# Chunked state-space mixer with grouped norm, output projection and LoRA-adapted dense layer

A Trainium2 kernel in raw Bass, and a series of changes to it. Each change is traced through the code, then its result is given.

The kernel walks 64 units, 8 groups of 8, and each engine runs its own unrolled copy of that loop. PE projects the inputs and forms the diagonal, carry and output products. ScalarE does the activations and the high parts of split operands. Vector does the convolution taps, the state chain and the sums into `y`, and Pool gates `y` and forms low parts. One `y` buffer serves all units, while `y_high`, `y_low`, `out_high` and `out_low` are rings of 4 slots. Within the loop over the units only semaphore counts order the engines, and Vector also waits on its own counts where one of its instructions depends on another.

## The inputs

The reference program's inputs, by name, type and shape:

~~~text
L0_attn_x: float32 [2, 512, 512]
L0_attn_in_proj_w: float32 [18560, 512]
L0_attn_conv_w: float32 [10240, 1, 4]
L0_attn_conv_b: float32 [10240]
L0_attn_dt_bias: float32 [128]
L0_attn_A_log: float32 [128]
L0_attn_D: float32 [128]
L0_attn_norm_w: float32 [8192]
L0_attn_out_proj_w: float32 [512, 8192]
L0_ffn_W: float32 [512, 512]
L0_ffn_b: float32 [512]
L0_ffn_A: float32 [16, 16, 512]
L0_ffn_B: float32 [16, 512, 16]
L0_ffn_probs: float32 [16]
~~~

## The kernel

This version passes the check below. Parts that the changes do not touch are left out, as marked.

~~~python
from contextlib import ExitStack
import numpy as np
import concourse.bass as bass
from concourse import mybir
F32 = mybir.dt.float32
F32R = mybir.dt.float32r
ALU = mybir.AluOpType
ACT = mybir.ActivationFunctionType
BATCH, SEQ, HID = 2, 512, 512
HEADS, HEAD_DIM, STATE, GROUPS, TAPS = 128, 64, 128, 8, 4
INTER = HEADS * HEAD_DIM
P = 128
CHUNKS = SEQ // P
LATER = CHUNKS - 1
KT = HID // P
UNITS = INTER // GROUPS // P
PAIR = P // HEAD_DIM
GH = HEADS // GROUPS
HALF = UNITS // 2
ALL = GROUPS * UNITS
GROUP_TILES = 2 + 2 * UNITS
NEXT_B, NEXT_C = 12, 15
TILES = 2 + GROUPS * GROUP_TILES - 2
NORM_EPS = 1e-5
DT_MAX = 100.0
RAW, SPLIT, RING = 3, 3, 4
PRELOADED = RAW + SPLIT
TABLE_STORES = 16 * 2
DMA_SCRATCH = 8192
def reached(eng, semaphore, value):
    if not isinstance(value, int) or value > 0:
        eng.wait_ge(semaphore, value)
def over_groups(eng, body):
    for g in range(GROUPS):
        body(g, g == GROUPS - 1)
def unit(g, last, j):
    if j < 0:
        return None if isinstance(g, int) and g == 0 else (g - 1, j + UNITS, UNITS * g + j)
    if j < UNITS:
        return g, j, UNITS * g + j
    return None if last else (g + 1, j - UNITS, UNITS * g + j)
def place(g, q):
    if q < UNITS - 2 or isinstance(g, int) and g == GROUPS - 1:
        return 2 * q
    return 2 * q + 1 if q == UNITS - 2 else 2 * q + 2
def tile_number(g, at):
    return 2 + GROUP_TILES * g + at
def splits_of(g, last, j):
    ahead = unit(g, last, j + 2)
    first = {4: [(g, NEXT_B)], 5: [(g, NEXT_C)]}.get(j, []) if not last else []
    return first + ([(ahead[0], place(ahead[0], ahead[1]) + i) for i in range(2)] if ahead else [])
def emptied(k, c):
    return CHUNKS * (k - 2) + c + 1
def flushed(j):
    return [(j - 2 - j % 2 + i) % RING for i in range(2)]
def build(nc, x, w_in, w_dt, conv_bc, unit_cols, dt_bias, a_log, w_out, w_dense, lora_a, lora_b, probs,
          bias, out):
    scratch = lambda name, shape: nc.dram_tensor(name, shape, F32, kind="Internal").ap()
# ... lines 59 to 65 left out
    with ExitStack() as ctx:
        sb = lambda name, shape, dt=F32: ctx.enter_context(nc.sbuf_tensor(name, shape, dt))
        psum = lambda name, shape: ctx.enter_context(nc.psum_tensor(name, shape, F32))
# ... lines 69 to 80 left out
        sem = lambda name: ctx.enter_context(nc.semaphore(name))
# ... lines 82 to 93 left out
def prologue(nc, banks, x_high, x_low, mixed, ident, causal, eps_col, buffers, loads, counts, x_tokens, w_dt,
# ... lines 95 to 102 left out
    TB = BATCH * CHUNKS
    ER = lora_a.shape[0] // P
    TURNS = 4
    with ExitStack() as ctx:
        sb = lambda name, shape, dt=F32: ctx.enter_context(nc.sbuf_tensor(name, shape, dt))
        sem = lambda name: ctx.enter_context(nc.semaphore(name))
# ... lines 109 to 240 left out
            def project(t, b):
                to = (head_bank, g_bank, x_bank)[t][:, b]
                pe.wait_ge(w_low_ready, t + 1)
                for k in range(KT):
                    pe.matmul(to, w_high[:, t, k], x_high[:, b, k], start=(k == 0), stop=False)
                    pe.matmul(to, w_high[:, t, k], x_low[:, b, k], start=False, stop=False)
                    mm = pe.matmul(to, w_low[:, t, k], x_high[:, b, k], start=False, stop=(k == KT - 1))
                mm.then_inc(projected, 1)
# ... lines 249 to 275 left out
        def _(s):
            def std_of(tb):
                s.wait_ge(moments_ready, tb + 1)
                s.activation(std[:, tb:tb + 1], moments[:, tb, 1:2], ACT.Sqrt, bias=eps_col[:]).then_inc(std_ready, 1)
# ... lines 280 to 285 left out
            def exp_of(b):
                s.wait_ge(z_ready, b + 1)
                s.activation(small[:, b], z[:, b], ACT.Abs).then_inc(abs_ready, 1)
                s.wait_ge(abs_ready, b + 1)
                s.activation(small[:, b], small[:, b], ACT.Exp, scale=-1.0).then_inc(exp_ready, 1)
            def log_of(b):
                s.wait_ge(one_ready, b + 1)
                s.activation(logged[:, b], one_plus[:, b], ACT.Ln).then_inc(log_ready, 1)
            def inverse_of(b):
                s.wait_ge(log_ready, b + 1)
                s.activation(inverse[:, b], logged[:, b], ACT.Exp, scale=-1.0).then_inc(inverse_ready, 1)
# ... lines 297 to 316 left out
            def bc_tap0(t, src):
                s.wait_ge(projected, BATCH * (t + 1))
                s.activation(bc_conv[:, t], src, ACT.Identity, scale=tap_bc[:, t, TAPS - 1:TAPS],
                             bias=tap_bc[:, t, TAPS:TAPS + 1]).then_inc(bc_tap0_ready, 1)
            def high_part(t):
                s.wait_ge(raw_in[t % RAW], 32)
                s.wait_ge(projected, BATCH * (t + 1 - SPLIT))
                s.activation(w_high[:, t % SPLIT], raw[:, t % RAW], ACT.Copy).then_inc(w_high_ready, 1)
# ... lines 325 to 357 left out
            for k in range(KT):
                s.wait_ge(lora_product, k + 1)
                s.activation(dense[:, k], head_bank[:, k % 2], ACT.Copy).then_inc(lora_out, 1)
        @block.vector
        def _(v):
            def stats_of(tb):
                v.wait_ge(x_in[tb], 16)
                v.bn_stats(stats[:, tb], xt[:, tb]).then_inc(stats_ready, 1)
            def moments_of(tb):
                v.wait_ge(stats_ready, tb + 1)
                v.bn_aggr(moments[:, tb], stats[:, tb]).then_inc(moments_ready, 1)
            def rstd_of(tb):
                v.wait_ge(std_ready, tb + 1)
                v.reciprocal(rstd[:, tb:tb + 1], std[:, tb:tb + 1]).then_inc(rstd_ready, 1)
            def normed(tb):
# ... lines 373 to 376 left out
                v.tensor_scalar(xn[:, tb % 2], xt[:, tb], moments[:, tb, 0:1], rstd[:, tb:tb + 1],
                                ALU.subtract, ALU.mult).then_inc(xn_ready, 1)
            def low_of(tb):
                b, c = tb // CHUNKS, tb % CHUNKS
                at = slice(c * P, (c + 1) * P)
                v.wait_ge(high_ready, tb + 1)
                v.tensor_tensor(x_low[:, b, :, at], bank[tb % TURNS][:].rearrange("p (k t) -> p k t", k=KT),
                                x_high[:, b, :, at].bitcast(F32), ALU.subtract).then_inc(low_ready, 1)
            def z_of(b):
                v.wait_ge(dt_product, b + 1)
                v.tensor_scalar(z[:, b], bank[4 + b][:], dtb[:, 0:1], None, ALU.add).then_inc(z_ready, 1)
            def one_plus_of(b):
                v.wait_ge(exp_ready, b + 1)
                v.tensor_scalar(one_plus[:, b], small[:, b], 1.0, None, ALU.add).then_inc(one_ready, 1)
            def lost_of(b):
                v.wait_ge(one_ready, b + 1)
                v.scalar_tensor_tensor(out=lost[:, b], in0=one_plus[:, b], scalar=1.0, in1=small[:, b],
                                       op0=ALU.subtract, op1=ALU.subtract).then_inc(lost_ready, 1)
            def ratio_of(b):
                v.wait_ge(lost_ready, b + 1)
                v.wait_ge(inverse_ready, b + 1)
                v.tensor_tensor(lost[:, b], lost[:, b], inverse[:, b], ALU.mult).then_inc(ratio_ready, 1)
            def log1p_of(b):
                v.wait_ge(ratio_ready, b + 1)
                v.wait_ge(log_ready, b + 1)
                v.tensor_tensor(logged[:, b], logged[:, b], lost[:, b], ALU.subtract).then_inc(log1p_ready, 1)
            def softplus_of(b):
                v.wait_ge(z_ready, b + 1)
                v.wait_ge(log1p_ready, b + 1)
                v.scalar_tensor_tensor(out=dt[:, b], in0=z[:, b], scalar=0.0, in1=logged[:, b], op0=ALU.max,
                                       op1=ALU.add).then_inc(softplus_ready, 1)
            def clipped(b):
                v.wait_ge(softplus_ready, b + 1)
                v.tensor_scalar(dt[:, b], dt[:, b], DT_MAX, 0.0, ALU.min, ALU.max).then_inc(dt_ready, 1)
            def dta_of(b):
                v.wait_ge(dt_ready, b + 1)
                v.tensor_scalar(dta[:, b], dt[:, b], a_neg[:, 0:1], None, ALU.mult).then_inc(dta_ready, 1)
            def sums_of(b):
                v.wait_ge(dta_ready, b + 1)
# ... lines 416 to 420 left out
            def bc_tap(i, t, src):
# ... lines 422 to 425 left out
                v.scalar_tensor_tensor(out=bc_conv[:, t, :, i:], in0=src[:, :, 0:SEQ - i],
                                       scalar=tap_bc[:, t, TAPS - 1 - i:TAPS - i], in1=bc_conv[:, t, :, i:],
                                       op0=ALU.mult, op1=ALU.add)\
                 .then_inc(bc_tap_chain if i < TAPS - 1 else bc_conv_ready, 1)
            def tap(i):
                if i == 1:
                    v.wait_ge(tap0_ready, 1)
                else:
                    v.wait_ge(tap_chain, i - 1)
                v.scalar_tensor_tensor(out=hs[:, 0, :, i:], in0=x_bank[:, :, 0:SEQ - i],
                                       scalar=cols[:, 0, TAPS - 1 - i:TAPS - i], in1=hs[:, 0, :, i:],
                                       op0=ALU.mult, op1=ALU.add).then_inc(tap_chain if i < TAPS - 1 else conv_ready, 1)
            for tb in range(TB + 3):
                if tb < TB:
# ... lines 440 to 448 left out
                if tb == 5:
                    v.wait_ge(wdt_ready, 1)
                    v.tensor_tensor(wdt_low[:], wdt[:], wdt_high[:].bitcast(F32), ALU.subtract).then_inc(wdt_ready, 1)
            v.wait_ge(a_exp_ready, 1)
            v.tensor_scalar(a_neg[:], a_neg[:], -1.0, None, ALU.mult).then_inc(a_ready, 1)
            z_of(0)
            z_of(1)
# ... lines 456 to 478 left out
            v.wait_ge(causal_ready, 1)
def mixer(nc, banks, x_high, x_low, mixed, ident, causal, eps_col, buffers, loads, counts, w_in, conv_bc,
          unit_cols, w_out, bias, dense_dram, sums_dram, grown_dram, table_dram, chunk_dram, out_tokens):
    x_bank, g_bank, d_bank, heads = banks
    out_bank = [x_bank[:, 0], x_bank[:, 1], d_bank[:, 0], d_bank[:, 1]]
    head_bank = [heads[:, 0], heads[:, 1]]
    last_bank = head_bank + out_bank[0:2]
    raw, w_high, w_low, tap_bc, cols, bc_conv, hs, scores, grown_rows = buffers
    raw_in, tap_bc_in, cols_in, (sums_stored, grown_stored, tables_stored), dense_stored, sums_in, grown_in = loads
    (w_high_ready, w_low_ready, projected, bc_tap0_ready, bc_tap_chain, bc_conv_ready, tap0_ready, tap_chain,
     conv_ready) = counts
    TB = BATCH * CHUNKS
    DT, SUMS, DECAY = range(3)
    with ExitStack() as ctx:
        sb = lambda name, shape, dt=F32: ctx.enter_context(nc.sbuf_tensor(name, shape, dt))
        sem = lambda name: ctx.enter_context(nc.semaphore(name))
# ... lines 495 to 523 left out
                             "std_ready", "rstd_ready", "out_done", "added", "mixed_ready"))
        dense, dense_high, dense_low = x_high[:, 0].bitcast(F32), x_low[:, 0], x_high[:, 0]
        bias_row = bc_conv[:, 0, 0]
        xn = hs[:, 0]
        xt_high, xt_low = w_high, w_low
        xn_bank = [g_bank[:, 0], g_bank[:, 1]]
        product_bank = [d_bank[:, 0], d_bank[:, 1], heads[:, 0], heads[:, 1]]
        stats, moments = sb("stats2", [P, TB, 6]), sb("moments2", [P, TB, 2])
        std, rstd = sb("std2", [P, TB]), sb("rstd2", [P, TB])
        (dense_in, bias_in, mean_ready, ln_std_ready, ln_rstd_ready, xn_ready, xt_turned, xt_high_ready, xt_ready,
         product, biased, ready, stored) = (
            sem(n) for n in ("dense_in", "bias_in", "mean_ready", "ln_std_ready", "ln_rstd_ready", "xn_ready2",
                             "xt_turned", "xt_high_ready", "xt_ready",
                             "product", "biased", "result_ready", "stored2"))
        stats_link, dense_high_ready, dense_low_ready, last_high_ready, last_low_ready = (
            sem(n) for n in ("stats_link", "dense_high_ready", "dense_low_ready", "last_high_ready",
                             "last_low_ready"))
        block = ctx.enter_context(nc.Block())
        def bank_of(j, c):
            return last_bank[c] if j == UNITS + 1 else out_bank[c]
        def table_of(kind, b, q):
            return tables[:, b, q // HALF, kind, PAIR * (q % HALF):PAIR * (q % HALF + 1)]
        @block.sync
        def _(sp):
            def load_weight(g, at):
                n, slot = tile_number(g, at), (2 + at) % RAW
                sp.wait_ge(w_low_ready, n + 1 - RAW)
                sp.dma_start(raw[:, slot].rearrange("p k f -> p (k f)"), w_in[n]).then_inc(raw_in[slot], 16)
            def load_out(k, s):
                reached(sp, out_low_ready, k - 1)
                sp.dma_start(out_raw[:, s], w_out[k]).then_inc(out_raw_in[s], 16)
            def load_sums(k, s, b):
                reached(sp, diag_done, BATCH * (k - 2) + b + 1)
                sp.dma_start(scores[:, s, b].rearrange("p r c l -> p (r c l)"),
                             sums_dram[b * ALL + k].partition_broadcast(P)).then_inc(sums_in[s][b], 16)
            def load_grown(k, b):
                reached(sp, y_sum, BATCH * (k - 1) + b + 1)
# ... lines 561 to 576 left out
            def load_cols(g, half):
                reached(sp, y_low_ready, UNITS * (g - 1) + (half + 1) * HALF)
                sp.dma_start(cols[:, half * HALF:(half + 1) * HALF].rearrange("p q k -> p (q k)"),
                             unit_cols[2 * g + half]).then_inc(cols_in[half], 16)
# ... lines 581 to 630 left out
        def _(pe):
            def project(g, at, b, to):
                n, slot = tile_number(g, at), (2 + at) % SPLIT
                if b == 0:
                    pe.wait_ge(w_low_ready, n + 1)
                for k in range(KT):
                    pe.matmul(to, w_high[:, slot, k], x_high[:, b, k], start=(k == 0), stop=False)
                    pe.matmul(to, w_high[:, slot, k], x_low[:, b, k], start=False, stop=False)
                    mm = pe.matmul(to, w_low[:, slot, k], x_high[:, b, k], start=False, stop=(k == KT - 1))
                mm.then_inc(projected, 1)
# ... lines 641 to 646 left out
            def diagonal(k, s, b):
                if k == 0:
                    pe.wait_ge(b_tok_ready, 1)
                pe.wait_ge(scores_ready, BATCH * k + b + 1)
                pe.wait_ge(xdt_ready, BATCH * k + b + 1)
                for c in range(CHUNKS):
# ... lines 653 to 656 left out
            def carry(k, b):
                pe.wait_ge(state_ready, BATCH * k + b + 1)
                for c in range(LATER):
                    mm = pe.matmul(head_bank[b][:, c * P:(c + 1) * P], state[:, b, c].rearrange("p r d -> p (r d)"),
                                   c_feat[:, b, (c + 1) * P:(c + 2) * P], start=True, stop=True)
                mm.then_inc(carried, 1)
            def turn_hs(k, s, b):
# ... lines 664 to 667 left out
                mm.then_inc(turned, 1)
            def bc_of(b, to):
                for c in range(CHUNKS):
                    at = slice(c * P, (c + 1) * P)
                    mm = pe.matmul(to[:, b, at], bc_conv[:, 0, b, at], bc_conv[:, 1, b, at], start=True, stop=True)
                mm.then_inc(bc_product, 1)
            def turn_b(b, to):
                for c in range(LATER):
                    mm = pe.transpose(to[:, b, c * P:(c + 1) * P], bc_conv[:, 0, b, c * P:(c + 1) * P], ident[:])
                mm.then_inc(b_turned, 1)
            def turn_squares():
                for tb in range(TB):
                    b, at = tb // CHUNKS, slice(tb % CHUNKS * P, (tb % CHUNKS + 1) * P)
                    mm = pe.transpose(g_bank[:, b, at], square_sum[:, b, at], ident[:])
                mm.then_inc(squares_turned, 1)
            def out_part(j, c, i):
                b, q, at = j % 2, flushed(j)[i], slice(c * P, (c + 1) * P)
                to = bank_of(j, c)
                pe.matmul(to, y_high[:, q, b, at], out_high[:, q], start=(i == 0), stop=False)
                pe.matmul(to, y_high[:, q, b, at], out_low[:, q], start=False, stop=False)
                return pe.matmul(to, y_low[:, q, b, at], out_high[:, q], start=False, stop=(i == 1))
            def out_product(j, c):
                out_part(j, c, 0)
                out_part(j, c, 1).then_inc(out_done, 1)
            def turn_xn(tb):
                pe.wait_ge(xn_ready, tb + 1)
                if tb >= 2:
                    pe.wait_ge(xt_ready, tb - 1)
                for k in range(KT):
                    mm = pe.transpose(xn_bank[tb % 2][:, k * P:(k + 1) * P], xn[:, tb % 2, k * P:(k + 1) * P],
                                      ident[:])
                mm.then_inc(xt_turned, 1)
            def product_of(tb):
                to = product_bank[tb % len(product_bank)]
                pe.wait_ge(xt_ready, tb + 1)
                if tb == 0:
                    pe.wait_ge(dense_low_ready, KT)
                if tb in (2, 3):
                    pe.wait_ge(added, emptied(ALL + 1, tb - 2))
                if tb >= len(product_bank):
                    pe.wait_ge(ready, tb + 1 - len(product_bank))
                for k in range(KT):
                    high, low = xt_high[:, tb % SPLIT, k], xt_low[:, tb % SPLIT, k]
# ... lines 711 to 714 left out
            def later_outs(j, k):
                pe.wait_ge(skip_added, k + 1)
                for c in (2, 3):
                    out_product(j, c)
            def body(g, last):
                for j in range(UNITS):
# ... lines 721 to 726 left out
                    if ahead:
                        pe.wait_ge(conv_ready, k + 1)
                        for b in range(BATCH):
                            reached(pe, added, emptied(k - 1, b))
# ... lines 731 to 750 left out
                        if turn_over:
                            pe.wait_ge(bc_ready, g + 2)
                        for b in range(BATCH):
                            project(ahead[0], x_at + 1, b, g_bank[:, b])
                    if j == 0:
                        pe.wait_ge(c_ready, g + 1)
                    if not ahead:
                        pe.wait_ge(added, emptied(k - 1, 0))
                        out_product(j, 0)
                    for b in range(BATCH):
                        carry(k, b)
                    if k > 1 and ahead:
                        pe.wait_ge(y_low_ready, k - j % 2)
                        pe.wait_ge(out_low_ready, k - j % 2)
                        for c in (0, 1):
                            pe.wait_ge(conv_ready, k + 2)
                            out_product(j, c)
                    if not ahead:
                        pe.wait_ge(added, emptied(k - 1, 1))
                        out_product(j, 1)
                    if j in (4, 5) and not last:
                        pe.wait_ge(gate_ready, BATCH * (k + 2))
                        for b in range(BATCH):
                            project(g, (NEXT_B, NEXT_C)[j - 4], b, g_bank[:, b])
                    if ahead:
                        for b in range(BATCH):
# ... lines 777 to 795 left out
            turn_b(1, heads)
            pe.wait_ge(bc_silu, 2)
            for b in range(BATCH):
                bc_of(b, d_bank)
            over_groups(pe, body)
            later_outs(UNITS - 1, ALL - 1)
            pe.wait_ge(y_low_ready, ALL - 1)
            for c in range(CHUNKS):
                pe.wait_ge(added, emptied(ALL - 1, c))
                out_part(UNITS, c, 0)
            pe.wait_ge(carry_scaled, BATCH * ALL)
            for c in (0, 1):
                out_part(UNITS + 1, c, 0)
            pe.wait_ge(out_low_ready, ALL)
            pe.wait_ge(last_low_ready, 1)
            for c in range(CHUNKS):
                out_part(UNITS, c, 1).then_inc(out_done, 1)
            pe.wait_ge(last_low_ready, 2)
            for c in (0, 1):
                out_part(UNITS + 1, c, 1).then_inc(out_done, 1)
            pe.wait_ge(square_added, (UNITS - 1) * GROUPS)
            turn_squares()
            for c in (2, 3):
                pe.wait_ge(added, emptied(ALL, c - 2))
                out_product(UNITS + 1, c)
            turn_xn(0)
            turn_xn(1)
            product_of(0)
            for tb in range(2, TB):
                turn_xn(tb)
# ... lines 826 to 828 left out
        def _(s):
            def high_part(g, at):
                n, slot = tile_number(g, at), (2 + at) % SPLIT
                s.wait_ge(raw_in[slot], 16 * (n // RAW + 1) if isinstance(n, int) else
                          16 * (GROUP_TILES // RAW * g + (2 + at) // RAW + 1))
                reached(s, projected, BATCH * (n + 1 - SPLIT))
                s.activation(w_high[:, slot], raw[:, slot], ACT.Copy).then_inc(w_high_ready, 1)
            def differences(k, g, q, b):
                if q % HALF == 0:
# ... lines 838 to 845 left out
            def decays(k, q, b):
                s.wait_ge(relu_ready, BATCH * k + b + 1)
                s.activation(scores[:, q % 2, b], scores[:, q % 2, b], ACT.Exp, scale=-1.0).then_inc(exp_ready, 1)
            def tap0(g, q, k):
                if q % HALF == 0:
# ... lines 851 to 855 left out
            def bc_tap0(g, t):
                s.wait_ge(tap_bc_in, 16 * (g + 2))
                s.wait_ge(projected, BATCH * (tile_number(g, (NEXT_B, NEXT_C)[t]) + 1))
                s.activation(bc_conv[:, t], g_bank[:], ACT.Identity, scale=tap_bc[:, t, TAPS - 1:TAPS],
                             bias=tap_bc[:, t, TAPS:TAPS + 1]).then_inc(bc_tap0_ready, 1)
            def silu_hs(k, i):
                s.wait_ge(conv_ready, k + 1)
                s.activation(hs[:, i], hs[:, i], ACT.Silu).then_inc(hs_ready, 1)
            def silu_bc(g, t):
                s.wait_ge(bc_conv_ready, 2 * g + t + 1)
                s.activation(bc_conv[:, t], bc_conv[:, t], ACT.Silu).then_inc(bc_silu, 1)
            def silu_gate(g, q, k, b):
                s.wait_ge(projected, BATCH * tile_number(g, place(g, q) + 1) + b + 1)
                s.activation(gate[:, q % 2, b], g_bank[:, b], ACT.Silu).then_inc(gate_ready, 1)
            def keep_b(g, turned_b):
                s.wait_ge(b_turned, BATCH * (g + 1))
                reached(s, states_added, BATCH * UNITS * g)
                s.activation(b_tok[:].rearrange("p b c n -> p b (c n)"), turned_b[:, :, 0:LATER * P], ACT.Copy)\
                 .then_inc(b_tok_ready, 1)
            def keep_c(g):
                s.wait_ge(bc_silu, 2 * g + 2)
                reached(s, carried, BATCH * UNITS * g)
                s.activation(c_feat[:], bc_conv[:, 1], ACT.Copy).then_inc(c_ready, 1)
            def finish(g, q, k):
                s.wait_ge(y_ready, BATCH * (k + 1))
                reached(s, out_done, CHUNKS * (k - 2))
                s.activation(y_high[:, q % RING], y[:], ACT.Copy, scale=norm_col[:, q:q + 1]).then_inc(y_high_ready, 1)
                if q == 0:
                    reached(s, squares_turned, g)
                    s.activation(square_sum[:], y[:], ACT.Square).then_inc(squared, 1)
                else:
                    s.activation(gate[:, q % 2], y[:], ACT.Square).then_inc(squared, 1)
            def finish_last():
                q = UNITS - 1
                reached(s, out_done, CHUNKS * (ALL - 2))
                for b in range(BATCH):
                    s.wait_ge(y_ready, BATCH * (ALL - 1) + b + 1)
                    s.activation(y_high[:, q % RING, b], y[:, b], ACT.Copy, scale=norm_col[:, q:q + 1])\
                     .then_inc(last_high_ready, 1)
                s.activation(gate[:, q % 2], y[:], ACT.Square).then_inc(squared, 1)
            def group_std(done):
                s.wait_ge(var_done, done)
                reached(s, rstd_ready, done - 1)
                s.activation(g_std[:], squares[:], ACT.Sqrt, bias=eps_col[:], scale=1.0 / (INTER // GROUPS))\
                 .then_inc(std_ready, 1)
            def norm_std(pair):
                s.wait_ge(mean_ready, pair + 1)
                at = slice(2 * pair, 2 * pair + 2)
                s.activation(std[:, at], moments[:, at, 1], ACT.Sqrt, bias=eps_col[:]).then_inc(ln_std_ready, 1)
            def body(g, last):
                for j in range(UNITS + 1 if last else UNITS):
# ... lines 907 to 909 left out
                    if now and j == 0:
                        if g > 0:
                            keep_b(g, g_bank)
                        keep_c(g)
                    if j in (5, 6) and not last:
                        bc_tap0(g, j - 5)
                    if j == UNITS:
                        finish_last()
                    elif prev:
                        finish(*prev)
                    if now:
                        s.wait_ge(out_raw_in[j % 2], 16 * (HALF * g + j // 2 + 1))
                        reached(s, out_done, CHUNKS * (k - 2))
                        s.activation(out_high[:, j % RING], out_raw[:, j % 2], ACT.Copy).then_inc(out_high_ready, 1)
                    if j == 1 and g > 0:
                        group_std(g)
# ... lines 926 to 945 left out
                    if last and j == UNITS - 1:
                        s.wait_ge(dense_in, 16)
                        for i in range(KT):
                            s.activation(dense_high[:, i], dense[:, i], ACT.Copy).then_inc(dense_high_ready, 1)
            silu_bc(0, 0)
            silu_bc(0, 1)
# ... lines 952 to 975 left out
        def _(v):
            def tap(i, g, q, k):
                if i == 1:
                    v.wait_ge(tap0_ready, k + 1)
                else:
                    v.wait_ge(tap_chain, (TAPS - 2) * k + i - 1)
                v.scalar_tensor_tensor(out=hs[:, q % 2, :, i:], in0=x_bank[:, :, 0:SEQ - i],
                                       scalar=cols[:, q, TAPS - 1 - i:TAPS - i], in1=hs[:, q % 2, :, i:],
                                       op0=ALU.mult, op1=ALU.add).then_inc(tap_chain if i < TAPS - 1 else conv_ready, 1)
            def bc_tap(i, m, t):
                if i == 1:
# ... lines 987 to 989 left out
                v.scalar_tensor_tensor(out=bc_conv[:, t, :, i:], in0=g_bank[:, :, 0:SEQ - i],
                                       scalar=tap_bc[:, t, TAPS - 1 - i:TAPS - i], in1=bc_conv[:, t, :, i:],
                                       op0=ALU.mult, op1=ALU.add)\
                 .then_inc(bc_tap_chain if i < TAPS - 1 else bc_conv_ready, 1)
            def y_low_part(q, k):
                v.wait_ge(y_high_ready, k + 1)
                v.scalar_tensor_tensor(out=y_low[:, q % RING], in0=y[:], scalar=norm_col[:, q:q + 1],
                                       in1=y_high[:, q % RING].bitcast(F32), op0=ALU.mult, op1=ALU.subtract)\
                 .then_inc(y_low_ready, 1)
            def last_y_low(b):
                q = UNITS - 1
                v.wait_ge(last_high_ready, b + 1)
                v.scalar_tensor_tensor(out=y_low[:, q % RING, b], in0=y[:, b], scalar=norm_col[:, q:q + 1],
                                       in1=y_high[:, q % RING, b].bitcast(F32), op0=ALU.mult, op1=ALU.subtract)\
                 .then_inc(last_low_ready, 1)
            def score(g, q, k, b):
                if q == 0:
                    v.wait_ge(bc_ready, g + 1)
                v.wait_ge(exp_ready, BATCH * k + b + 1)
                at = scores[:, q % 2, b].rearrange("p r c l -> p r (c l)")
                v.tensor_tensor(at, at, bc[:, b].rearrange("p c l -> p (c l)").unsqueeze(1)
                                .to_broadcast([P, PAIR, SEQ]), ALU.mult).then_inc(scores_ready, 1)
            def carried_state(g, q, k, b):
                u = BATCH * k + b
# ... lines 1014 to 1016 left out
                reached(v, carried, u - 1)
                v.tensor_copy(state[:, b, 0].rearrange("p r d -> p (r d)"), head_bank[b][:, 0:P]).then_inc(state_link, 1)
                for c in range(1, LATER):
                    v.wait_ge(state_link, u * (LATER - 1) + c)
                    for r in range(PAIR):
                        at = c * P + r * HEAD_DIM
                        op = v.scalar_tensor_tensor(
                            out=state[:, b, c, r], in0=state[:, b, c - 1, r],
                            scalar=chunk_tab[:, b, PAIR * q + r, c:c + 1], in1=head_bank[b][:, at:at + HEAD_DIM],
                            op0=ALU.mult, op1=ALU.add)
                    op.then_inc(state_link if c < LATER - 1 else state_ready, 1)
            def carry_part(k, b):
                u = BATCH * k + b
                v.wait_ge(carried, u + 1)
                v.wait_ge(grown_in[b], 32 * (k + 1))
                rows = grown[:, b].rearrange("p c l -> p (c l)")
                v.tensor_tensor(rows, head_bank[b][:, 0:LATER * P], rows, ALU.mult).then_inc(carry_scaled, 1)
            def skip(q, k):
                v.wait_ge(diag_done, BATCH * (k + 1))
                reached(v, squared, k)
                v.scalar_tensor_tensor(out=y[:], in0=hs[:, q % 2], scalar=d_col[:, q:q + 1], in1=d_bank[:],
                                       op0=ALU.mult, op1=ALU.add).then_inc(skip_added, 1)
            def add_carry(k, b):
                u = BATCH * k + b
                v.wait_ge(carry_scaled, u + 1)
                v.wait_ge(skip_added, k + 1)
                v.tensor_tensor(y[:, b, P:], y[:, b, P:], grown[:, b].rearrange("p c l -> p (c l)"), ALU.add)\
                 .then_inc(y_sum, 1)
# ... lines 1045 to 1054 left out
            def keep_bc(g, src):
                v.wait_ge(bc_product, BATCH * (g + 1))
                reached(v, scores_ready, BATCH * UNITS * g)
                v.tensor_tensor(bc[:].rearrange("p b c l -> p (b c) l"),
                                src[:].rearrange("p b (c l) -> p (b c) l", c=CHUNKS),
                                causal[:].unsqueeze(1).to_broadcast([P, TB, P]), ALU.mult).then_inc(bc_ready, 1)
            def add_outs(g, j, cs):
                k, b = UNITS * g + j, j % 2
                for c in cs:
                    to = acc[:, CHUNKS * b + c]
                    v.wait_ge(out_done, CHUNKS * (k - 2) + c + 1)
                    if j % UNITS in (2, 3):
                        v.tensor_copy(to, bank_of(j, c)).then_inc(added, 1)
                    else:
                        v.wait_ge(added, emptied(k - 2, c))
                        v.tensor_tensor(to, bank_of(j, c), to, ALU.add).then_inc(added, 1)
            def normed_out(done, at):
                v.wait_ge(added, emptied(UNITS * done + at // CHUNKS, at % CHUNKS))
                v.scalar_tensor_tensor(out=mixed[:, at], in0=acc[:, at], scalar=g_rstd[:, at:at + 1],
                                       in1=mixed[:, at], op0=ALU.mult, op1=ALU.add).then_inc(mixed_ready, 1)
            def squares_of(done):
                v.wait_ge(squares_turned, done)
                reached(v, std_ready, done - 1)
                v.tensor_reduce(squares[:], g_bank[:].rearrange("p b (c l) -> p (b c) l", c=CHUNKS),
                                mybir.AxisListType.X, ALU.add).then_inc(var_done, 1)
            def group_rstd(done):
                v.wait_ge(std_ready, done)
                reached(v, mixed_ready, TB * (done - 1))
                v.reciprocal(g_rstd[:], g_std[:]).then_inc(rstd_ready, 1)
                v.wait_ge(rstd_ready, done)
            def norm_stats(pair):
                v.wait_ge(mixed_ready, TB * (GROUPS - 1) + 2 * (pair + 1))
                for tb in (2 * pair, 2 * pair + 1):
                    op = v.bn_stats(stats[:, tb], mixed[:, tb])
                op.then_inc(stats_link, 1)
            def norm_moments(pair):
                v.wait_ge(stats_link, pair + 1)
                for tb in (2 * pair, 2 * pair + 1):
                    op = v.bn_aggr(moments[:, tb], stats[:, tb])
                op.then_inc(mean_ready, 1)
            def norm_rstd(pair):
                at = slice(2 * pair, 2 * pair + 2)
                v.wait_ge(ln_std_ready, pair + 1)
                v.reciprocal(rstd[:, at], std[:, at]).then_inc(ln_rstd_ready, 1)
            def normed(tb):
# ... lines 1100 to 1103 left out
                v.tensor_scalar(xn[:, tb % 2], mixed[:, tb], moments[:, tb, 0:1], rstd[:, tb:tb + 1],
                                ALU.subtract, ALU.mult).then_inc(xn_ready, 1)
            def low_of(tb):
                v.wait_ge(xt_high_ready, tb + 1)
                v.tensor_tensor(xt_low[:, tb % SPLIT].rearrange("p k t -> p (k t)"), xn_bank[tb % 2],
                                xt_high[:, tb % SPLIT].rearrange("p k t -> p (k t)").bitcast(F32), ALU.subtract)\
                 .then_inc(xt_ready, 1)
            def result(tb):
                v.wait_ge(product, tb + 1)
                v.wait_ge(biased, tb + 1)
                v.tensor_tensor(mixed[:, tb], product_bank[tb % len(product_bank)], mixed[:, tb], ALU.add).then_inc(ready, 1)
            def body(g, last):
                for j in range(UNITS):
# ... lines 1117 to 1130 left out
                    if k > 2:
                        add_outs(g, j - 1, (3,))
                    if scores_here:
                        score(g, j, k, 1)
                    if j == UNITS - 1 and not last:
                        keep_bc(g + 1, g_bank)
                    if prev and ahead:
                        y_low_part(prev[1], prev[2])
                    if j == 1 and g > 0:
                        group_rstd(g)
                    if g > 0:
                        for at in {1: (0, 1), 2: (2, 3, 4), 3: (5, 6, 7)}.get(j, ()):
                            normed_out(g, at)
                    if ahead:
                        tap(1, *ahead)
                    for b in range(BATCH):
                        carried_state(*now, b)
                    if ahead:
                        tap(2, *ahead)
                        tap(3, *ahead)
                        skip(j, k)
                        for b in range(BATCH):
                            carry_part(k, b)
                        for b in range(BATCH):
                            add_carry(k, b)
                    else:
                        y_low_part(prev[1], prev[2])
                        v.wait_ge(y_low_ready, k)
                        skip(j, k)
                        for b in range(BATCH):
                            carry_part(k, b)
                            add_carry(k, b)
                    if k > 1:
                        add_outs(g, j, (0, 1))
                    if j in (4, 5) and not last:
                        for b in range(BATCH):
                            score(*ahead, b)
            keep_bc(0, d_bank)
            over_groups(v, body)
            add_outs(GROUPS - 1, UNITS - 1, (2, 3))
            for b in range(BATCH):
                last_y_low(b)
            add_outs(GROUPS - 1, UNITS, range(CHUNKS))
            squares_of(GROUPS)
            group_rstd(GROUPS)
            def summed(pair):
                for tb in (2 * pair, 2 * pair + 1):
                    normed_out(GROUPS, tb)
# ... lines 1179 to 1219 left out
        def _(pool):
            def low_part(g, at):
                n, slot = tile_number(g, at), (2 + at) % SPLIT
                pool.wait_ge(w_high_ready, n + 1)
                pool.tensor_tensor(w_low[:, slot], raw[:, slot], w_high[:, slot].bitcast(F32), ALU.subtract)\
                    .then_inc(w_low_ready, 1)
            def add_squares(g, q, k):
                pool.wait_ge(squared, k + 1)
                if q == 0:
                    return
                reached(pool, square_added, (UNITS - 1) * g + q - 1)
                pool.tensor_tensor(square_sum[:], square_sum[:], gate[:, q % 2], ALU.add).then_inc(square_added, 1)
            def gated(q, k, b):
                u = BATCH * k + b
                pool.wait_ge(y_sum, u + 1)
                pool.wait_ge(gate_ready, u + 1)
                pool.tensor_tensor(y[:, b], y[:, b], gate[:, q % 2, b], ALU.mult).then_inc(y_ready, 1)
            def decayed(q, k, b):
                u = BATCH * k + b
                pool.wait_ge(xdt_ready, u + 1)
                reached(pool, states_added, u - 1)
                col = table_of(DECAY, b, q)[:, :, 0:LATER].rearrange("p r c -> p c r")
                pool.tensor_tensor(xdecay[:, b], xdt[:, b, 0:LATER],
                                   col.unsqueeze(3).to_broadcast([P, LATER, PAIR, HEAD_DIM]), ALU.mult)\
                    .then_inc(xdecay_ready, 1)
            def body(g, last):
                for j in range(UNITS):
                    k = UNITS * g + j
                    prev = unit(g, last, j - 1)
                    splits = splits_of(g, last, j)
                    for b in range(BATCH):
                        decayed(j, k, b)
                    if last and j == UNITS - 1:
                        pool.wait_ge(scores_ready, BATCH * ALL)
                    for at in splits[:1]:
                        low_part(*at)
                    if prev:
                        add_squares(*prev)
                    pool.wait_ge(out_high_ready, k + 1)
                    pool.tensor_tensor(out_low[:, j % RING], out_raw[:, j % 2], out_high[:, j % RING].bitcast(F32),
                                       ALU.subtract).then_inc(out_low_ready, 1)
                    for at in splits[1:]:
                        low_part(*at)
# ... lines 1263 to 1267 left out
            for k in range(KT):
                pool.wait_ge(dense_high_ready, k + 1)
                pool.tensor_tensor(dense_low[:, k], dense[:, k], dense_high[:, k].bitcast(F32), ALU.subtract)\
                    .then_inc(dense_low_ready, 1)
            pool.wait_ge(bias_in, 16)
            for tb in range(TB):
                pool.wait_ge(xn_ready, tb + 1)
                pool.tensor_tensor(mixed[:, tb], mixed[:, tb], bias_row, ALU.add).then_inc(biased, 1)
def kernel(**inputs):
    from concourse import bacc
# ... lines 1278 to 1280 left out
    def tiles(w):
        return w.reshape(-1, P, KT, P).transpose(0, 3, 2, 1).reshape(-1, P, KT * P)
# ... lines 1283 to 1309 left out
    args = [nc.dram_tensor(k, v.shape, F32, kind="ExternalInput").ap() for k, v in arrays.items()]
    out = nc.dram_tensor("out", a["attn_x"].shape, F32, kind="ExternalOutput").ap()
# ... lines 1312 to 1315 left out
~~~

## The check

Each version is built for the chip and then run in the instruction-level simulator with its race detector on. The run must end, and the outputs must be finite and agree with the reference within bounds. A version can fail by a data race (a PSUM bank conflict among them), a semaphore race, a deadlock, NaN or inf, wrong values, a read of memory that it has not written, or a refusal by the build. The simulator fills memory that was never written with NaN and refuses most reads of bytes that still belong to an earlier tile.

## Change 1, to the kernel above

~~~diff
--- before.py
+++ after.py
@@ -1160,6 +1160,7 @@
                         for b in range(BATCH):
                             carry_part(k, b)
                             add_carry(k, b)
+                        y_low_part(prev[1], prev[2])
                     if k > 1:
                         add_outs(g, j, (0, 1))
                     if j in (4, 5) and not last:
~~~

The change adds a second call of `y_low_part(prev[1], prev[2])` for the last unit, placed after its `skip`, `carry_part` and `add_carry` calls. Two things are to be checked: whether `y` still holds the previous unit's finished values, with no other engine writing it, when the added call reads it, and whether each count awaited on `y_low_ready` still stands for the `y_low` slot its waiter reads.

At the last unit `k` is 63. `skip(j, k)` writes all of `y` with unit 63's sum, and each `add_carry` adds into `y[:, b, P:]`. The added call comes straight after `add_carry(k, 1)`. Its only wait is `y_high_ready` 63, which `finish` counts for unit 62 and which says nothing of unit 63. So `y` holds unit 63's sum instead of unit 62's values, and no count orders the read of `y[:, 1, P:]` behind the Vector write directly in front of it. The `y_sum` counts also free `gated` on Pool to write `y` during this read.

`y_low_ready` is 63 after the first call and 64 after the added one. PE reads slot 2 in `out_part(UNITS, c, 0)` after waiting for 63 and for `added` 245 upwards. Count 245 comes from `add_outs(g, j, (0, 1))`, queued behind the added call, so PE would multiply the rewritten, wrong slot.

That fault lies downstream. The unordered read of `y` is met first, as the added call issues.

Verdict: it fails with a data race.

Result: the version failed with a data race.

~~~text
RaceCondition: Single-core race (core 0)
READ(y) without proper synchronization with prior op WRITE(y) which is DVE instruction #1907, but this READ is only synchronized with DVE instructions through #1906.
Prior Instruction I-18770 : DVE TensorTensor wait:S[skip_added]>=64 out=[dt.float32@y_set+640:[[1024, 128], [1, 384]]] in=[dt.float32@y_set+640:[[1024, 128], [1, 384]], dt.float32@grown_rows_set+384:[[768, 128], [1, 384]]] op=AluOpType.add  update:S[y_sum]++1
[cut]
~~~

## Change 2, to the kernel above

~~~diff
--- before.py
+++ after.py
@@ -1154,12 +1154,11 @@
                         for b in range(BATCH):
                             add_carry(k, b)
                     else:
-                        y_low_part(prev[1], prev[2])
-                        v.wait_ge(y_low_ready, k)
                         skip(j, k)
                         for b in range(BATCH):
                             carry_part(k, b)
                             add_carry(k, b)
+                        y_low_part(prev[1], prev[2])
                     if k > 1:
                         add_outs(g, j, (0, 1))
                     if j in (4, 5) and not last:
~~~

The change moves the last unit's `y_low_part` from before `skip` to after the `add_carry` calls, and removes the Vector wait on `y_low_ready`. Two things are to be checked: whether `y` still holds the previous unit's gated values when `y_low_part` reads it, and whether the write of `y` by `gated` on the Pool engine is ordered against that read.

In the last unit `k` is 63, and the moved call needs the gated `y` of unit 62. `skip(j, k)` now comes first and writes all of `y`; then each `add_carry` adds `grown` into `y[:, b, P:]`. The wait in `y_low_part` is `y_high_ready` 63, counted by `finish` for unit 62. `add_carry(k, 1)` waited for `carry_scaled` 128, which orders Vector behind `carry_part(k, 1)`, but nothing covers the write by `add_carry` itself. The read of `y[:, 1, P:]` follows it unordered, and the Trainium skill's VectorE page says that the DRAIN does not make such a same-engine read after write safe. The data is also unit 63's, so `y_low` would be wrong.

`gated` for unit 63 waits for `y_sum` 127 and 128, counted by the two `add_carry` calls, and for `gate_ready`. It awaits nothing from `y_low_part`, so Pool's write races with the read too. The Vector pair is met no later than that: the two are neighbours in one queue, `gated` for batch 1 starts only after that same `add_carry` finishes, and `gated` for batch 0, even if earlier, races with this same read.

Verdict: it fails with a data race.

Result: the version failed with a data race.

~~~text
RaceCondition: Single-core race (core 0)
READ(y) without proper synchronization with prior op WRITE(y) which is DVE instruction #1906, but this READ is only synchronized with DVE instructions through #1905.
Prior Instruction I-18767 : DVE TensorTensor wait:S[skip_added]>=64 out=[dt.float32@y_set+640:[[1024, 128], [1, 384]]] in=[dt.float32@y_set+640:[[1024, 128], [1, 384]], dt.float32@grown_rows_set+384:[[768, 128], [1, 384]]] op=AluOpType.add  update:S[y_sum]++1
[cut]
~~~

## Change 3, to the kernel above

~~~diff
--- before.py
+++ after.py
@@ -1155,7 +1155,6 @@
                             add_carry(k, b)
                     else:
                         y_low_part(prev[1], prev[2])
-                        v.wait_ge(y_low_ready, k)
                         skip(j, k)
                         for b in range(BATCH):
                             carry_part(k, b)
~~~

The change removes the Vector engine's wait on `y_low_ready` between `y_low_part` and `skip` in the last unit. Two things are to be checked: whether the write of `y` by `skip` is still ordered after the read of `y` by `y_low_part`, and whether the waits left in `skip`, on `diag_done` and `squared`, cover every other engine's access to the old `y`.

At `k` 63, `y_low_part(prev[1], prev[2])` reads `y` for unit 62 and counts `y_low_ready` to 63. `skip` is now the next Vector instruction and overwrites all of `y`. Vector's last wait on its own work is in `carried_state` for batch 1: `v.wait_ge(state_link, u * (LATER - 1) + c)` with `u` 127 and `c` 2, which is 256. That covers the `c` 1 instructions. The two `c` 2 instructions and then `y_low_part` come after it, so no count ties the write of `y` to that read.

`skip` waits for `diag_done` 128, from PE, and `squared` 63, from ScalarE. `finish` for unit 62 reads `y` twice up to that `squared` count and began after `y_ready` 126, so ScalarE and Pool are covered. Neither count comes from `y_low_part`, and the write races with Vector's own read.

The Trainium skill's PSUM page calls the Vector queue strict FIFO, so on a chip the older read starts first; the check still asks for a count between the two.

Verdict: it fails with a data race.

Result: the version failed with a data race.

~~~text
RaceCondition: Single-core race (core 0)
WRITE(y) without proper synchronization with prior op READ(y) which is DVE instruction #1902, but this WRITE is only synchronized with DVE instructions through #1899.
Prior Instruction I-18754 : DVE TensorScalarPtr wait:S[y_high_ready]>=63 out=[dt.float32r@y_low_set+2048:[[4096, 128], [1, 1024]]] in=[dt.float32@y_set:[[1024, 128], [1, 1024]], dt.float32@cols_set+48:[[56, 128], [7, 1]], dt.float32@y_high_set+2048:[[4096, 128], [1, 1024]]] op0=AluOpType.mult reverse0=False op1=AluOpType.subtract reverse1=False apply_transpose=False is_tensor_scalar_addr=False is_scalar_tensor_tensor=True is_tensor_tensor_scan=False negate_second_output=False  update:S[y_low_ready]++1
[cut]
~~~

## Change 4, to the kernel above

~~~diff
--- before.py
+++ after.py
@@ -682,10 +682,9 @@
                 mm.then_inc(squares_turned, 1)
             def out_part(j, c, i):
                 b, q, at = j % 2, flushed(j)[i], slice(c * P, (c + 1) * P)
-                to = bank_of(j, c)
-                pe.matmul(to, y_high[:, q, b, at], out_high[:, q], start=(i == 0), stop=False)
-                pe.matmul(to, y_high[:, q, b, at], out_low[:, q], start=False, stop=False)
-                return pe.matmul(to, y_low[:, q, b, at], out_high[:, q], start=False, stop=(i == 1))
+                pe.matmul(out_bank[c], y_high[:, q, b, at], out_high[:, q], start=(i == 0), stop=False)
+                pe.matmul(out_bank[c], y_high[:, q, b, at], out_low[:, q], start=False, stop=False)
+                return pe.matmul(out_bank[c], y_low[:, q, b, at], out_high[:, q], start=False, stop=(i == 1))
             def out_product(j, c):
                 out_part(j, c, 0)
                 out_part(j, c, 1).then_inc(out_done, 1)
@@ -754,20 +753,17 @@
                             project(ahead[0], x_at + 1, b, g_bank[:, b])
                     if j == 0:
                         pe.wait_ge(c_ready, g + 1)
-                    if not ahead:
-                        pe.wait_ge(added, emptied(k - 1, 0))
-                        out_product(j, 0)
                     for b in range(BATCH):
                         carry(k, b)
-                    if k > 1 and ahead:
+                    if k > 1:
                         pe.wait_ge(y_low_ready, k - j % 2)
                         pe.wait_ge(out_low_ready, k - j % 2)
                         for c in (0, 1):
-                            pe.wait_ge(conv_ready, k + 2)
+                            if ahead:
+                                pe.wait_ge(conv_ready, k + 2)
+                            else:
+                                pe.wait_ge(added, emptied(k - 1, c))
                             out_product(j, c)
-                    if not ahead:
-                        pe.wait_ge(added, emptied(k - 1, 1))
-                        out_product(j, 1)
                     if j in (4, 5) and not last:
                         pe.wait_ge(gate_ready, BATCH * (k + 2))
                         for b in range(BATCH):
@@ -799,24 +795,17 @@
                 bc_of(b, d_bank)
             over_groups(pe, body)
             later_outs(UNITS - 1, ALL - 1)
-            pe.wait_ge(y_low_ready, ALL - 1)
+            pe.wait_ge(out_low_ready, ALL)
             for c in range(CHUNKS):
                 pe.wait_ge(added, emptied(ALL - 1, c))
                 out_part(UNITS, c, 0)
-            pe.wait_ge(carry_scaled, BATCH * ALL)
-            for c in (0, 1):
-                out_part(UNITS + 1, c, 0)
-            pe.wait_ge(out_low_ready, ALL)
-            pe.wait_ge(last_low_ready, 1)
+            pe.wait_ge(y_low_ready, ALL)
             for c in range(CHUNKS):
                 out_part(UNITS, c, 1).then_inc(out_done, 1)
-            pe.wait_ge(last_low_ready, 2)
-            for c in (0, 1):
-                out_part(UNITS + 1, c, 1).then_inc(out_done, 1)
             pe.wait_ge(square_added, (UNITS - 1) * GROUPS)
             turn_squares()
-            for c in (2, 3):
-                pe.wait_ge(added, emptied(ALL, c - 2))
+            for c in range(CHUNKS):
+                pe.wait_ge(added, emptied(ALL, c))
                 out_product(UNITS + 1, c)
             turn_xn(0)
             turn_xn(1)
@@ -1155,7 +1144,6 @@
                             add_carry(k, b)
                     else:
                         y_low_part(prev[1], prev[2])
-                        v.wait_ge(y_low_ready, k)
                         skip(j, k)
                         for b in range(BATCH):
                             carry_part(k, b)
@@ -1167,9 +1155,8 @@
                             score(*ahead, b)
             keep_bc(0, d_bank)
             over_groups(v, body)
+            y_low_part(UNITS - 1, ALL - 1)
             add_outs(GROUPS - 1, UNITS - 1, (2, 3))
-            for b in range(BATCH):
-                last_y_low(b)
             add_outs(GROUPS - 1, UNITS, range(CHUNKS))
             squares_of(GROUPS)
             group_rstd(GROUPS)
@@ -1249,8 +1236,6 @@
                     splits = splits_of(g, last, j)
                     for b in range(BATCH):
                         decayed(j, k, b)
-                    if last and j == UNITS - 1:
-                        pool.wait_ge(scores_ready, BATCH * ALL)
                     for at in splits[:1]:
                         low_part(*at)
                     if prev:
~~~

The change makes `out_part` always write `out_bank[c]`, regroups the last unit's output products, replaces `last_y_low` with one `y_low_part` call, and drops several waits. Two things are to be checked: whether `y_high_ready` reaches the `ALL` that `y_low_part(UNITS - 1, ALL - 1)` awaits, and whether `add_outs` reads, through `bank_of`, the same bank that `out_part` wrote for every `j` and `c`.

`y_high_ready` is counted by `finish`, once for each of units 0 to 62, which makes 63. For unit 63 ScalarE takes `if j == UNITS:` and runs `finish_last`, which counts `last_high_ready`. `y_low_part(UNITS - 1, ALL - 1)` awaits 64, so Vector would park there, after its loop.

`out_part` now writes `out_bank[c]` for every `j`. `bank_of` agrees for `j` up to `UNITS`, but for `UNITS + 1` it returns `last_bank[c]`: two banks of `heads` and then two of `x_bank`, against two of `x_bank` and then two of `d_bank`. All four differ, so `add_outs` at that `j` would add the wrong banks.

Both faults lie past `over_groups(v, body)`. Inside it, at `k` 63, `y_low_part(prev[1], prev[2])` reads `y` and `skip` overwrites it next, without `v.wait_ge(y_low_ready, k)`. Vector's last wait on itself, `state_link` 256 in `carried_state`, precedes that read, and `skip` awaits only `diag_done` 128 from PE and `squared` 63 from ScalarE. The write races with the read, and this is met first.

Verdict: it fails with a data race.

Result: the version failed with a data race.

~~~text
RaceCondition: Single-core race (core 0)
WRITE(y) without proper synchronization with prior op READ(y) which is DVE instruction #1902, but this WRITE is only synchronized with DVE instructions through #1899.
Prior Instruction I-18755 : DVE TensorScalarPtr wait:S[y_high_ready]>=63 out=[dt.float32r@y_low_set+2048:[[4096, 128], [1, 1024]]] in=[dt.float32@y_set:[[1024, 128], [1, 1024]], dt.float32@cols_set+48:[[56, 128], [7, 1]], dt.float32@y_high_set+2048:[[4096, 128], [1, 1024]]] op0=AluOpType.mult reverse0=False op1=AluOpType.subtract reverse1=False apply_transpose=False is_tensor_scalar_addr=False is_scalar_tensor_tensor=True is_tensor_tensor_scan=False negate_second_output=False  update:S[y_low_ready]++1
[cut]
~~~
